# A change to a kernel

A Trainium2 kernel in Tile. Each change is traced through the code before it is run; then its result is given, and at the end why.

## The kernel

This version passes the check below. Parts that the changes do not touch are left out, as marked.

~~~python
from contextlib import ExitStack
import concourse.bass as bass
import concourse.tile as tile
from concourse import mybir
from concourse.bass import ds
from concourse.masks import make_identity
from concourse._compat import with_exitstack
F32 = mybir.dt.float32
F32R = mybir.dt.float32r
BF16 = mybir.dt.bfloat16
I32 = mybir.dt.int32
I16 = mybir.dt.int16
AF = mybir.ActivationFunctionType
OP = mybir.AluOpType
AX = mybir.AxisListType
PSUM = bass.MemoryType.PSUM
DRAM = bass.MemoryType.DRAM
# ... lines 18 to 22 left out
J = 18
S = J * 128
# ... lines 25 to 32 left out
):
    pool = ctx.enter_context(tc.tile_pool(name="flag", bufs=1))
    flag = pool.tile([1, 1], I32, name="flag")
# ... lines 36 to 49 left out
):
    nc = tc.nc
    N, D = x.shape
    E = src.shape[0]
    H, C1 = a_src1.shape
    HC = H * C1
    C2 = W2.shape[1]
    P = 125
    NB = N // P
    F = E // P
    NK1, NK2 = D // 128, HC // 128
    R1, R2 = HC + 2 * H, C2 + 2
    GB = 4
    NG = (NB + GB - 1) // GB
    assert NB * P == N and F * P == E and E >= S and NB <= 128
    const = ctx.enter_context(tc.tile_pool(name="const", bufs=1))
    dram = ctx.enter_context(tc.tile_pool(name="dram", bufs=1, space=DRAM))
    table1 = dram.tile([N, HC], F32, name="table1")
    table2 = dram.tile([N, C2], F32, name="table2")
# ... lines 69 to 75 stand in the diff
    make_identity(nc, ident)
    ident_b = const.tile([128, 128], BF16, name="ident_b")
    nc.vector.tensor_copy(ident_b, ident)
    ones_r = const.tile([1, P], F32R, name="ones_r")
    nc.vector.tensor_scalar(ones_r, ident[0:1, :P], 0.0, 1.0, op0=OP.mult, op1=OP.add)
    eps = const.tile([128, 1], F32, name="eps")
    nc.vector.memset(eps, EPS)
    iota_i = const.tile([128, 128], I32, name="iota_i")
    nc.gpsimd.iota(iota_i, pattern=[[1, 128]], base=0, channel_multiplier=0)
    iota_f = const.tile([128, 128], F32, name="iota_f")
    nc.vector.tensor_copy(iota_f, iota_i)
    node_i = const.tile([128, NB], I32, name="node_i")
    nc.gpsimd.iota(node_i, pattern=[[P, NB]], base=0, channel_multiplier=1)
    node_f = const.tile([128, NB], F32, name="node_f")
    nc.vector.tensor_copy(node_f, node_i)
    starts = const.tile([1, NB], I32, name="starts")
# ... lines 92 to 98 stand in the diff
    asad2 = const.tile([P, NB, 2], F32, name="asad2")
    def bcast(vec, n, parts=P):
        return bass.AP(tensor=vec.tensor, offset=vec.offset, ap=[[0, parts], [1, n]])
    def rows(t, b):
        return t[b * P:(b + 1) * P, :]
    def by_chunk(vec, pool, n, name):
        t = pool.tile([128, n], F32, name=name)
        nc.sync.dma_start(t, vec.rearrange("(k p) -> p k", p=128))
        return t
    def parts_of(vec, n, pool, name):
        v = pool.tile([1, n], F32, name=name + "_f")
        nc.sync.dma_start(v, vec[None, :])
        r = pool.tile([1, 2, n], F32R, name=name + "_r")
        nc.vector.tensor_copy(r[:, 0, :], v)
        nc.vector.tensor_sub(r[:, 1, :], v, r[:, 0, :].bitcast(F32))
# ... lines 114 to 133 stand in the diff
            d_i = ep.tile([P, F + 1], I32, name="d_i")
            nc.sync.dma_start(d_i[:, :F], dst.rearrange("(p f) -> p f", f=F))
            nc.sync.dma_start(d_i[:P - 1, F:], dst.rearrange("(p f) -> p f", f=F)[1:, 0:1])
            nc.sync.dma_start(d_i[P - 1:, F:], dst[E - 1:E][None, :])
            s_i = ep.tile([P, F], I32, name="s_i")
            nc.sync.dma_start(s_i, src.rearrange("(p f) -> p f", f=F))
            d_f = ep.tile([P, F + 1], F32, name="d_f")
            nc.vector.tensor_copy(d_f, d_i)
            d16 = ep.tile([P, F], I16, name="d16")
            nc.vector.tensor_copy(d16, d_f[:, :F])
            nc.sync.dma_start(dst16_d.rearrange("(p f) -> p f", f=F), d16)
            cnt = ep.tile([P, NB + 1], F32, name="cnt")
            less = ep.tile([P, NB, F], BF16, name="less")
            nc.vector.tensor_tensor(less, d_f[:, None, :F].to_broadcast([P, NB, F]),
                                    base_f[:P, :, None].to_broadcast([P, NB, F]), OP.is_lt)
            nc.vector.tensor_reduce(cnt[:, :NB], less, axis=AX.X, op=OP.add)
            down = ep.tile([P, F], F32, name="down")
            nc.vector.tensor_tensor(down, d_f[:, :F], d_f[:, 1:], OP.is_gt)
            nc.vector.tensor_reduce(cnt[:, NB:], down, axis=AX.X, op=OP.add)
# ... lines 153 to 159 left out
            nc.vector.tensor_scalar(st_f, tot[:, :NB], float(E - S), None, op0=OP.min)
# ... lines 161 to 163 left out
            nc.vector.tensor_scalar(bad[:, NB - 1:NB], tot[:, NB - 1:NB], float(E - S), None, op0=OP.is_lt)
            nc.vector.tensor_sub(bad[:, :NB - 1], tot[:, 1:NB], tot[:, :NB - 1])
            nc.vector.tensor_scalar(bad[:, :NB - 1], bad[:, :NB - 1], float(S), None, op0=OP.is_gt)
            flag_f = ep.tile([1, 1], F32, name="flag_f")
            nc.vector.tensor_reduce(flag_f, bad, axis=AX.X, op=OP.max)
            nc.vector.tensor_copy(flag, flag_f)
            s_f = ep.tile([P, F], F32, name="s_f")
            nc.vector.tensor_copy(s_f, s_i)
            _, lo = divided(ep, s_f, [P, F], "sl")
# ... lines 173 to 183 stand in the diff
                wd = ep.tile([128, 128], I32, name="wd", bufs=2)
                ws = ep.tile([128, 128], I32, name="ws", bufs=2)
                for k in range(n):
                    st = start_of(b0 + k)
                    nc.sync.dma_start(wd[k * J:(k + 1) * J, :],
                                      dst[ds(st, S)].rearrange("(j p) -> j p", p=128))
# ... lines 190 to 195 stand in the diff
                    pt = pe.tile([128, 512], F32, name="pe")
                    nc.tensor.transpose(pt[:, :n * J], tf[:n * J, :], ident[:n * J, :n * J])
                    nc.vector.tensor_copy(to[:, b0 * J:(b0 + n) * J], pt[:, :n * J])
            nc.vector.tensor_tensor(rel_s.rearrange("p (b j) -> p b j", j=J),
                                    dst_s.rearrange("p (b j) -> p b j", j=J),
                                    base_f[:, :, None].to_broadcast([128, NB, J]), OP.subtract)
            nc.vector.tensor_copy(idx_s, src_s)
            q, _ = divided(ep, src_s, [128, NB * J], "sh")
            nc.vector.tensor_copy(hi_s, q)
            nc.vector.memset(keep, 0.0)
            nc.vector.tensor_tensor(keep[:NB, 1:S], k16[:, 1:], k16[:, :S - 1], OP.is_equal)
# ... lines 207 to 217 stand in the diff
            nc.sync.dma_start(ab, bcast(a, heads * cols, 128))
            for k in range(nk):
                t = tmp.tile([128, heads, cols], F32, name="at" + tags, tag=tags + "t")
                nc.gpsimd.tensor_tensor(t.rearrange("p h c -> p (h c)"), w[:, k, :heads * cols], ab, OP.mult)
# ... lines 222 to 238 stand in the diff
            tc.tile_pool(name="pd1", bufs=1, space=PSUM) as pp:
        w1 = wp.tile([128, NK1, R1], F32, name="w1")
        for k in range(NK1):
            nc.scalar.dma_start(w1[:, k, :HC], W1[k * 128:(k + 1) * 128, :])
        fold(dp, "f1", w1, NK1, H, C1, a_src1, a_dst1)
        f = R1 // 3
        hT = None
# ... lines 246 to 252 stand in the diff
            nc.sync.dma_start(xt, rows(x, b))
            mu, rstd = norm_stats(dp, xt, D)
            nc.vector.tensor_scalar(xt, xt, mu, rstd, op0=OP.subtract, op1=OP.mult)
            o = (b % GB) * P
            for k0 in range(0, NK1, 3):
                pt = pp.tile([128, 4, 128], F32, name="pt", bufs=2)
                for k in range(3):
                    nc.tensor.transpose(pt[:, k, :P], xt[:, (k0 + k) * 128:(k0 + k + 1) * 128], ident[:P, :P])
                nc.scalar.activation(hT[:, k0:k0 + 3, o:o + P], pt[:, :3, :P], AF.Relu)
            row = dp.tile([P, HC], F32, name="row")
            for i in range(3):
                pm = pp.tile([P, 512], F32, name="pm", bufs=4)
                for k in range(NK1):
                    nc.tensor.matmul(pm[:, :f], hT[:, k, o:o + P], w1[:, k, i * f:(i + 1) * f],
                                     start=(k == 0), stop=(k == NK1 - 1))
                n = min(f, HC - i * f)
                nc.scalar.activation(row[:, i * f:i * f + n], pm[:, :n], AF.Copy)
                if n < f:
                    nc.vector.tensor_copy(asad1[:, b, :], pm[:, n:f])
# ... lines 272 to 278 stand in the diff
        with tc.tile_pool(name="so", bufs=1) as so:
            own = so.tile([128, J, V, NB], F32, name="own")
            with tc.tile_pool(name="sb", bufs=2) as sb:
                part = sb.tile([P, 3, NB * V], BF16, name="part", bufs=1)
                rest = sb.tile([P, NB * V], F32, name="rest", bufs=1)
                flat = asad.rearrange("p b v -> p (b v)")
                nc.vector.tensor_copy(part[:, 0, :], flat)
                nc.vector.tensor_sub(rest, flat, part[:, 0, :])
                nc.vector.tensor_copy(part[:, 1, :], rest)
                nc.vector.tensor_sub(part[:, 2, :], rest, part[:, 1, :])
                tabs = sb.tile([P, 3, heads, NB], BF16, name="tabs", bufs=1)
                tabd = sb.tile([P, NB, 3, V], BF16, name="tabd", bufs=1)
                for i in range(3):
                    v = part[:, i, :].rearrange("p (b v) -> p b v", v=V)
                    nc.vector.tensor_copy(tabs[:, i], v[:, :, :heads].rearrange("p b h -> p h b"))
                    nc.vector.tensor_copy(tabd[:, :, i, :], v)
                for b in range(NB):
                    st = start_of(b)
                    bd = sb.tile([128, S], I16, name="bd", bufs=1)
                    nc.sync.dma_start(bd, dst16_d[ds(st, S)][None, :].to_broadcast([128, S]))
                    bs = sb.tile([128, S], I16, name="bs", bufs=1)
                    nc.sync.dma_start(bs, slo16_d[ds(st, S)][None, :].to_broadcast([128, S]))
                    ohd = sb.tile([128, S], BF16, name="ohd")
                    nc.vector.tensor_scalar(ohd, bd, node_f[:, b:b + 1], None, op0=OP.is_equal)
                    ohs = sb.tile([128, S], BF16, name="ohs")
                    nc.vector.tensor_scalar(ohs, bs, node_f[:, 0:1], None, op0=OP.is_equal)
                    ohh = sb.tile([128, J, NB], F32, name="ohh")
                    nc.vector.tensor_tensor(
                        ohh, iota_f[:, None, :NB].to_broadcast([128, J, NB]),
                        hi_s[:, b * J:(b + 1) * J, None].to_broadcast([128, J, NB]), OP.is_equal)
                    pick = sb.tile([128, J, heads, NB], F32, name="pick")
                    for j0 in range(0, J, G):
                        n = min(G, J - j0)
                        pq = pp.tile([128, 512], F32, name="pq", bufs=5)
# ... lines 313 to 317 left out
                        nc.vector.tensor_tensor(
                            pick[:, j0:j0 + n], q,
                            ohh[:, j0:j0 + n, None, :].to_broadcast([128, n, heads, NB]), OP.mult)
                    nc.vector.tensor_reduce(al[:, :, :, b], pick, axis=AX.X, op=OP.add)
                    pd = pp.tile([128, J, 3, V], F32, name="pd", bufs=1)
# ... lines 323 to 325 left out
                    nc.vector.tensor_reduce(own[:, :, :, b], pd.rearrange("p j t v -> p j v t"),
                                            axis=AX.X, op=OP.add)
# ... lines 328 to 330 left out
            with tc.tile_pool(name="sr", bufs=1) as sr:
                xs = sr.tile([R, S], F32, name="xs")
                fw = sr.tile([R, S], F32, name="fw")
                bw = sr.tile([R, S], F32, name="bw")
                eo = sr.tile([128, J, heads, NB], F32, name="eo")
                m = sr.tile([128, J, heads, NB], F32, name="m")
                s = sr.tile([128, J, heads, NB], F32, name="s")
                a_s, a_d = own[:, :, :heads, :], own[:, :, heads:, :]
                def to_rows(t):
                    for j0 in range(0, J, 4):
                        n = min(4, J - j0)
                        pq = pp.tile([128, 512], F32, name="pq", bufs=5)
# ... lines 343 to 345 left out
                        nc.scalar.activation(xs[:, j0 * 128:(j0 + n) * 128], pq[:R, :n * 128], AF.Copy)
                def to_slots(t, then):
                    for j0 in range(0, J, G):
                        n = min(G, J - j0)
                        pq = pp.tile([128, 512], F32, name="pq", bufs=5)
# ... lines 351 to 354 left out
                to_rows(al)
                nc.vector.tensor_tensor_scan(fw, pen[:R, 0:S], xs, 0.0, op0=OP.add, op1=OP.max)
                nc.vector.tensor_tensor_scan(bw[:, ::-1], pen[:R, 1:S + 1][:, ::-1], xs[:, ::-1], 0.0,
# ... lines 358 to 362 left out
                nc.vector.tensor_add(al, al, a_d)
                nc.vector.scalar_tensor_tensor(fl(al), fl(al), SLOPE, fl(al), op0=OP.mult, op1=OP.max)
                nc.vector.tensor_sub(al, al, m)
                nc.scalar.activation(al, al, AF.Exp)
                nc.vector.tensor_add(eo, a_s, a_d)
                nc.vector.scalar_tensor_tensor(fl(eo), fl(eo), SLOPE, fl(eo), op0=OP.mult, op1=OP.max)
                nc.vector.tensor_sub(eo, eo, m)
                nc.scalar.activation(eo, eo, AF.Exp)
                to_rows(al)
                nc.vector.tensor_tensor_scan(fw, keep[:R, 0:S], xs, 0.0, op0=OP.mult, op1=OP.add)
                nc.vector.tensor_tensor_scan(bw[:, ::-1], keep[:R, 1:S + 1][:, ::-1], xs[:, ::-1], 0.0,
                                             op0=OP.mult, op1=OP.add)
                nc.vector.tensor_add(fw, fw, bw)
                nc.vector.tensor_sub(fw, fw, xs)
                to_slots(fw, lambda js, p: nc.vector.tensor_add(s[:, js], p, eo[:, js]))
# ... lines 378 to 392 stand in the diff
        todo = iter(())
        for b in range(NB):
# ... lines 395 to 401 stand in the diff
                                     start=(k == 0), stop=False)
            for j in range(J):
                c = b * J + j
                g = gp.tile([128, width], F32R, name="g", bufs=ahead)
                gf = g.bitcast(F32)
# ... lines 407 to 414 stand in the diff
                        cs = slice(h * cols, (h + 1) * cols)
                        a = al[:, j, h, b:b + 1]
                        nc.scalar.activation(hi[:, cs], gf[:, cs], AF.Copy, scale=a)
                        nc.vector.scalar_tensor_tensor(g[:, cs], gf[:, cs], a, hi[:, cs].bitcast(F32),
                                                       op0=OP.mult, op1=OP.subtract)
                    for t in (hi, g):
                        for i in range(2):
                            nc.tensor.matmul(pa[:, i, :f], oh[:, :P], t[:, i * f:(i + 1) * f],
                                             start=False, stop=(j == J - 1 and t is g))
                else:
                    w = gp.tile([128, heads, P], F32, name="w", bufs=4)
                    for h in range(heads):
                        a = al[:, j, h, b:b + 1]
                        if heads == 1:
                            nc.vector.tensor_scalar(w[:, h, :], iota_f[:, :P], rel_s[:, c:c + 1], a,
                                                    op0=OP.is_equal, op1=OP.mult)
                        else:
                            nc.scalar.activation(w[:, h, :], oh[:, :P].bitcast(F32), AF.Copy, scale=a)
# ... lines 433 to 449 stand in the diff
        for _ in todo:
# ... lines 451 to 464 stand in the diff
                nc.sync.dma_start(h0[:, :, :nb * P], h0T_d[gi][:, :, :nb * P])
                for half in range(2):
                    rt = wp.tile([128, GB, NK2 // 2, P], F32, name="rt", bufs=2)
                    for mi in range(NK2 // 2):
                        mm = half * (NK2 // 2) + mi
                        pm = pr.tile([128, 512], F32, name="pr", bufs=2)
                        for k in range(NK1):
                            nc.tensor.matmul(pm[:, :nb * P], wr1[:, k, mm * 128:(mm + 1) * 128],
                                             h0[:, k, :nb * P], start=(k == 0), stop=(k == NK1 - 1))
                        nc.scalar.activation(rt[:, :nb, mi, :], pm[:, :nb * P].rearrange("p (b n) -> p b n", n=P),
                                             AF.Identity, bias=br1_c[:, mm:mm + 1])
# ... lines 476 to 478 left out
        with tc.tile_pool(name="w2", bufs=1) as wp, tc.tile_pool(name="g1", bufs=1) as gp, \
                tc.tile_pool(name="e1", bufs=2) as ep, tc.tile_pool(name="pg1", bufs=1, space=PSUM) as pp:
            w2 = wp.tile([128, NK2, R2], F32, name="w2")
            for k in range(NK2):
                nc.scalar.dma_start(w2[:, k, :C2], W2[k * 128:(k + 1) * 128, :])
            b1_r = parts_of(b1, HC, wp, "b1")
            g1_c = by_chunk(g1, wp, NK2, "g1_c")
            be1_c = by_chunk(be1, wp, NK2, "be1_c")
            fold(wp, "f2", w2, NK2, 1, C2, a_src2, a_dst2)
# ... lines 488 to 501 stand in the diff
                        nc.scalar.activation(hT[:, k0 + k, :], pt[:, k, :P], AF.Relu,
                                             bias=be1_c[:, k0 + k:k0 + k + 1], scale=g1_c[:, k0 + k:k0 + k + 1])
                    nc.vector.tensor_add(hT[:, k0:k0 + 4, :], hT[:, k0:k0 + 4, :], rt[:, k0:k0 + 4, :])
                yield
                nc.sync.dma_start(h1T_d[b], hT)
                row = ep.tile([P, C2], F32, name="row2")
                halves = [(0, 384), (384, R2 - 384)]
                pms = [pp.tile([P, 512], F32, name=f"p2{i}", bufs=1) for i in range(2)]
                for k in range(NK2):
                    yield
                    for pm, (o, n) in zip(pms, halves):
                        nc.tensor.matmul(pm[:, :n], hT[:, k, :], w2[:, k, o:o + n],
                                         start=(k == 0), stop=(k == NK2 - 1))
                yield
                for pm, (o, n) in zip(pms, halves):
                    nc.scalar.activation(row[:, o:o + 384], pm[:, :384], AF.Copy)
# ... lines 518 to 527 stand in the diff
            for k in range(NK2):
                nc.scalar.dma_start(wr2[:, k, :], Wr2[k * 128:(k + 1) * 128, :])
            ball = wp.tile([P, C2], F32, name="ball")
            nc.sync.dma_start(ball, bcast(br2, C2))
# ... lines 532 to 567 stand in the diff
    tc: tile.TileContext,
    x, src, dst,
    W1, a_src1, a_dst1, b1, g1, be1, Wr1, br1,
    W2, a_src2, a_dst2, b2, g2, be2, Wr2, br2,
    out,
):
    nc = tc.nc
    N, D = x.shape
    E = src.shape[0]
    H, C1 = a_src1.shape
    HC = H * C1
    C2 = W2.shape[1]
    P = 125
    NB = N // P
    NT = E // P
    TB = 5
    KB = NT // TB
    CR = NT // TB
    assert NB * P == N and NT * P == E and KB * TB == NT and NB <= P and CR <= 128
    R1, R2 = HC + H, C2 + 4
    NK1, NK2 = D // 128, HC // 128
# ... lines 589 to 591 left out
    const = ctx.enter_context(tc.tile_pool(name="const", bufs=1))
    state = ctx.enter_context(tc.tile_pool(name="state", bufs=1))
    dram = ctx.enter_context(tc.tile_pool(name="dram", bufs=1, space=DRAM))
    table1 = dram.tile([N, R1], F32, name="table1")
    table2 = dram.tile([N, R2], F32, name="table2")
    res1_d = dram.tile([N, HC], F32, name="res1_d")
    res2_d = dram.tile([N, C2], F32, name="res2_d")
    items_d = dram.tile([2, NI], I16, name="items_d")
    ident = const.tile([128, 128], F32, name="ident")
    make_identity(nc, ident)
    eps = const.tile([128, 1], F32, name="eps")
    nc.vector.memset(eps, EPS)
    iota_i = const.tile([P, P], I32, name="iota_i")
    nc.gpsimd.iota(iota_i, pattern=[[1, P]], base=0, channel_multiplier=0)
    iota_f = const.tile([P, P], F32, name="iota_f")
    nc.vector.tensor_copy(iota_f, iota_i)
    base_f = const.tile([P, NB], F32, name="base_f")
    nc.vector.tensor_scalar(base_f, iota_f[:, :NB], float(P), None, op0=OP.mult)
    acc = state.tile([P, NB * R1], F32, name="acc")
    mx_all = state.tile([P, NB * H], F32, name="mx_all")
    s_all = state.tile([P, NB * H], F32, name="s_all")
    ad_all = state.tile([P, NB * H], F32, name="ad_all")
    dst_all = state.tile([P, NT + TB], F32, name="dst_all")
    src_all = state.tile([P, NT + TB], I32, name="src_all")
    items = state.tile([1, 2 * NI], I16, name="items")
    count = state.tile([1, 1], I32, name="count")
    def bcast(vec, n, parts=P):
        return bass.AP(tensor=vec.tensor, offset=vec.offset, ap=[[0, parts], [1, n]])
    def rows(t, b):
        return t[b * P:(b + 1) * P, :]
    def edges_prologue():
        with tc.tile_pool(name="ep", bufs=1) as ep, tc.tile_pool(name="epp", bufs=1, space=PSUM) as epp:
            mnmx = ep.tile([CR, 2, TB], F32, name="mnmx")
            for name, v, all_ in (("d", dst, dst_all), ("s", src, src_all)):
                vi = ep.tile([CR, TB, P], I32, name="vi")
# ... lines 627 to 629 left out
                pt = epp.tile([P, NT], F32, name="pt" + name)
                for c in range(TB):
                    nc.tensor.transpose(pt[:, c * CR:(c + 1) * CR], vf[:, c, :], ident[:CR, :CR])
                nc.vector.memset(all_[:, NT:], -1 if name == "d" else 0)
                nc.vector.tensor_copy(all_[:, :NT], pt)
                if name == "d":
                    nc.vector.tensor_reduce(mnmx[:, 0, :], vf, axis=AX.X, op=OP.min)
                    nc.vector.tensor_reduce(mnmx[:, 1, :], vf, axis=AX.X, op=OP.max)
            pr = epp.tile([NB, 2, 512], F32, name="pr")
            for m in range(2):
                for c in range(TB):
                    nc.tensor.transpose(pr[:, m, c * CR:(c + 1) * CR],
                                        mnmx[:, m, c:c + 1].to_broadcast([CR, NB]), ident[:CR, :CR])
            node_i = ep.tile([NB, 1], I32, name="node_i")
# ... lines 644 to 647 left out
            nc.vector.tensor_scalar(n1, n0, float(P - 1), None, op0=OP.add)
            ti = ep.tile([NB, NT], I32, name="ti")
# ... lines 650 to 653 left out
            nc.vector.tensor_scalar(rel, pr[:, 0, :NT], n1, None, op0=OP.is_le)
            nc.vector.scalar_tensor_tensor(rel, pr[:, 1, :NT], n0, rel, op0=OP.is_ge, op1=OP.mult)
# ... lines 656 to 658 left out
            nc.vector.tensor_scalar(t2, tf, -1.0, float(NT), op0=OP.mult, op1=OP.add)
            nc.vector.tensor_mul(cand[:, 1, :], t2, rel)
            ends = ep.tile([NB, 2], F32, name="ends")
            nc.vector.tensor_reduce(ends, cand, axis=AX.X, op=OP.max)
            lo = ep.tile([NB, 2], F32, name="lo")
            nc.vector.tensor_scalar(lo[:, 0:1], ends[:, 1:2], -1.0, float(NT), op0=OP.mult, op1=OP.add)
            nc.vector.tensor_sub(lo[:, 1:2], ends[:, 0:1], lo[:, 0:1])
            steps = ep.tile([NB, KB], F32, name="steps")
            nc.vector.tensor_scalar(steps, tf[:, :KB], float(TB), lo[:, 1:2], op0=OP.mult, op1=OP.is_lt)
            nblk = ep.tile([NB, 1], F32, name="nblk")
            nc.vector.tensor_reduce(nblk, steps, axis=AX.X, op=OP.add)
            bi = ep.tile([NB, NB], I32, name="bi")
            nc.gpsimd.iota(bi, pattern=[[1, NB]], base=0, channel_multiplier=-1)
            tri = ep.tile([NB, 2, NB], F32, name="tri")
            nc.vector.tensor_scalar(tri[:, 0, :], bi, 0.0, None, op0=OP.is_ge)
            nc.vector.tensor_scalar(tri[:, 1, :], bi, 0.0, None, op0=OP.is_gt)
            nblk_b = ep.tile([NB, P], F32, name="nblk_b")
            nc.vector.tensor_copy(nblk_b, nblk.to_broadcast([NB, P]))
            lo_b = ep.tile([NB, P], F32, name="lo_b")
            nc.vector.tensor_copy(lo_b, lo[:, 0:1].to_broadcast([NB, P]))
# ... lines 679 to 684 left out
            ii = ep.tile([P, NIK], I32, name="ii")
# ... lines 686 to 688 left out
            i_b = i_f[:, :, None].to_broadcast([P, NIK, NB])
            past = ep.tile([P, NIK, NB], F32, name="past")
            nc.vector.tensor_tensor(past, i_b, o[:, 0:1, :].to_broadcast([P, NIK, NB]), OP.is_ge)
            res = ep.tile([P, 2, NIK], F32, name="res")
            nc.vector.tensor_reduce(res[:, 0, :], past, axis=AX.X, op=OP.add)
            sel = ep.tile([P, NIK, NB], F32, name="sel")
            nc.vector.tensor_tensor(sel, i_b, o[:, 1:2, :].to_broadcast([P, NIK, NB]), OP.is_ge)
            nc.vector.tensor_sub(sel, sel, past)
            first = ep.tile([P, 1, NB], F32, name="first")
            nc.vector.scalar_tensor_tensor(first[:, 0, :], o[:, 1, :], -float(TB), o[:, 2, :],
                                           op0=OP.mult, op1=OP.add)
            nc.vector.tensor_mul(sel, sel, first.to_broadcast([P, NIK, NB]))
            nc.vector.tensor_reduce(res[:, 1, :], sel, axis=AX.X, op=OP.add)
            nc.vector.scalar_tensor_tensor(res[:, 1, :], i_f, float(TB), res[:, 1, :],
                                           op0=OP.mult, op1=OP.add)
            nc.vector.tensor_scalar(res[:, 0, :], res[:, 0, :], float(NB - 1), None, op0=OP.min)
            nc.vector.tensor_scalar(res[:, 1, :], res[:, 1, :], float(NT - 1), 0.0, op0=OP.min, op1=OP.max)
            resi = ep.tile([P, 2, NIK], I16, name="resi")
# ... lines 707 to 709 left out
    def fold(pool, tmp, tags, w, nk, heads, cols, a_s, a_d, name):
        wa = pool.tile([128, nk, 2 * heads], F32, name=name)
        for m, a in ((0, a_s), (1, a_d)):
            ab = tmp.tile([128, heads * cols], F32, name=name + "b", tag=tags[0])
            nc.sync.dma_start(ab, bcast(a, heads * cols, 128))
            for k in range(nk):
                t = tmp.tile([128, heads, cols], F32, name=name + "t", tag=tags[1])
                nc.gpsimd.tensor_tensor(t.rearrange("p h c -> p (h c)"), w[:, k, :], ab, OP.mult)
                nc.vector.tensor_reduce(wa[:, k, m * heads:(m + 1) * heads], t, axis=AX.X, op=OP.add)
        return wa
    def norm_stats(pool, z, n):
        f = n // 2
        st = pool.tile([P, 2, 6], F32, name="bn_st")
        for i in range(2):
            nc.vector.bn_stats(st[:, i, :], z[:, i * f:(i + 1) * f])
        mv = pool.tile([P, 2], F32, name="bn_mv")
        nc.vector.bn_aggr(mv, st)
        sd = pool.tile([P, 1], F32, name="bn_sd")
        nc.scalar.activation(sd, mv[:, 1:2], AF.Sqrt, bias=eps[:P])
        rstd = pool.tile([P, 1], F32, name="bn_rs")
        nc.vector.reciprocal(rstd, sd)
        return mv[:, 0:1], rstd
    def transposed(pool, psum, z, nk, func):
        zT = pool.tile([128, nk, P], F32, name="zT")
        for k0 in range(0, nk, 4):
            n = min(4, nk - k0)
            pt = psum.tile([128, 4, 128], F32, name="p_t", bufs=2)
            for k in range(n):
                nc.tensor.transpose(pt[:, k, :P], z[:, (k0 + k) * 128:(k0 + k + 1) * 128], ident[:P, :P])
            nc.scalar.activation(zT[:, k0:k0 + n, :], pt[:, :n, :P], func)
        return zT
    def dense(pool, psum, b, zT, nk, w, wa, wr, br_b, heads, cols, R, table, res_d):
        width = heads * cols
# ... lines 743 to 755 left out
        for i in range(2):
            pm = psum.tile([P, 512], F32, name="p_m", bufs=5)
            for k in range(nk):
                nc.tensor.matmul(pm[:, :f], zT[:, k, :], w[:, k, i * f:(i + 1) * f],
                                 start=(k == 0), stop=(k == nk - 1))
            nc.scalar.activation(row[:, i * f:(i + 1) * f], pm[:, :f], AF.Copy)
        nc.sync.dma_start(rows(table, b), row)
        for i in range(2):
            cs = slice(i * f, (i + 1) * f)
            rt = pool.tile([P, f], F32, name="rt")
            pm = psum.tile([P, 512], F32, name="p_m", bufs=5)
            for k in range(nk):
                nc.tensor.matmul(pm[:, :f], zT[:, k, :], wr[:, k, cs],
                                 start=(k == 0), stop=(k == nk - 1))
            nc.vector.tensor_add(rt, pm[:, :f], br_b[:, cs])
            nc.sync.dma_start(rows(res_d, b)[:, cs], rt)
    def attend(heads, cols, R, table):
        width = heads * cols
        f = width // 2
        n_items = nc.values_load(count[0:1, 0:1], min_val=0, max_val=NI)
        def item(iv, m):
            at = ds(iv, 1) if m == 0 else ds(iv + NI, 1)
            return nc.values_load(items[0:1, at], engines=[DVE], min_val=0,
                                  max_val=(NB if m == 0 else NT) - 1)
        with tc.tile_pool(name="gp", bufs=1) as gp, tc.tile_pool(name="lw", bufs=2) as lw, \
                tc.tile_pool(name="lp", bufs=1, space=PSUM) as lp:
            gs = [gp.tile([P, TB, R], F32, name=f"g{i}") for i in range(2)]
            def load(pipe, iv):
                b, t0 = item(iv, 0), item(iv, 1)
                rel = pipe.intermediate_tile([P, TB], F32, name="rel")
                nc.vector.tensor_tensor(rel, dst_all[:, ds(t0, TB)],
                                        base_f[:, ds(b, 1)].to_broadcast([P, TB]), OP.subtract)
                idx = pipe.intermediate_tile([P, TB], I32, name="idx")
                nc.vector.tensor_copy(idx, src_all[:, ds(t0, TB)])
                g = gs[pipe.idx_to_use]
                for j in range(TB):
                    nc.gpsimd.indirect_dma_start(
                        out=g[:, j, :], out_offset=None, in_=table[:, :],
                        in_offset=bass.IndirectOffsetOnAxis(ap=idx[:, j:j + 1], axis=0))
                return rel, idx
            def weigh(pipe, iv, loaded):
                rel, _ = loaded
                g = gs[pipe.idx_to_use]
                b = item(iv, 0)
                hs = ds(b * heads, heads)
                oh = pipe.intermediate_tile([P, TB, P], F32, name="oh")
                nc.vector.tensor_tensor(oh, iota_f[:, None, :].to_broadcast([P, TB, P]),
                                        rel[:, :, None].to_broadcast([P, TB, P]), OP.is_equal)
                pen = lw.tile([P, TB, P], F32, name="pen")
                nc.vector.tensor_scalar(pen, oh, -1.0, BIG, op0=OP.add, op1=OP.mult)
                po = lp.tile([P, 8, 128], F32, name="po")
                for j in range(TB):
                    nc.tensor.transpose(po[:, j, :P], oh[:, j, :], ident[:P, :P])
                ohT = lw.tile([P, TB, P], F32, name="ohT")
                nc.scalar.activation(ohT, po[:, :TB, :P], AF.Copy)
# ... lines 811 to 851 left out
            def add(pipe, iv, weighed):
                oh, r, ex = weighed
                g = gs[pipe.idx_to_use]
                b = item(iv, 0)
                ps = lp.tile([P, heads], F32, name="ps")
# ... lines 857 to 874 left out
    with tc.tile_pool(name="w1", bufs=1) as wp, tc.tile_pool(name="d1", bufs=2) as dp:
# ... lines 876 to 880 left out
        with tc.tile_pool(name="wr1", bufs=1) as wrp, tc.tile_pool(name="pd1", bufs=1, space=PSUM) as pp:
# ... lines 882 to 887 left out
            for b in range(NB):
                xt = dp.tile([P, D], F32, name="xt", bufs=3)
                nc.sync.dma_start(xt, rows(x, b))
                mu, rstd = norm_stats(dp, xt, D)
# ... lines 892 to 899 left out
    with tc.tile_pool(name="wr2", bufs=1) as wp, tc.tile_pool(name="d2", bufs=2) as dp, \
            tc.tile_pool(name="pd2", bufs=1, space=PSUM) as pp:
# ... lines 902 to 913 left out
        for b in range(NB):
# ... lines 915 to 922 left out
            mu, rstd = norm_stats(dp, z, HC)
# ... lines 924 to 930 left out
    with tc.tile_pool(name="v3", bufs=1) as wp, tc.tile_pool(name="d3", bufs=3) as dp:
# ... lines 932 to 937 left out
        for b in range(NB):
            rt = dp.tile([P, C2], F32, name="r2t")
            nc.sync.dma_start(rt, rows(res2_d, b))
            xt = dp.tile([P, C2], F32, name="x2t")
# ... lines 942 to 945 left out
            mu, rstd = norm_stats(dp, z, C2)
# ... lines 947 to 968 left out
    for i, (shape, dtype) in enumerate(_OUTS):
# ... lines 970 to 976 left out
~~~

## The check

Each version is built for the chip and then run in the instruction-level simulator with its race detector on. The run must end, and the outputs must be finite and agree with the reference within bounds. A version can fail by a data race, a semaphore race, a deadlock, NaN or inf, wrong values, a read of memory that it has not written, or a refusal by the build. The simulator fills memory that was never written with NaN and refuses most reads of bytes that still belong to an earlier tile. Tile gives a tile its slot at its first write; tiles of one tag take their slots in the order in which the code first writes them, while other ready work may be reordered; a deadlock over slots is found when the kernel is built. The race detector takes semaphore waits and drains, with what follows from them, as order. Queue order serves between TensorE's matmuls and transposes, except in the row-tile case below; on another engine it does not order a compute instruction's write after an earlier compute instruction's read, whatever the distance. It also counts as data races, when nothing orders them, two engines on one PSUM bank and 32-partition quadrant, reads included; two matmuls from different row tiles of one tiling mode into one bank and quadrant; and two Pool instructions in which different Q7 cores both read or both write the same 16 partitions, the cores being counted from each operand's start partition. A wait on an engine's compute instruction covers its earlier compute instructions. Most reads of SBUF or PSUM bytes last written under another tensor's name are refused, padding included.

## Change 1, to the kernel above

~~~diff
--- before.py
+++ after.py
@@ -69,7 +69,8 @@
     h0T_d = dram.tile([NG, 128, NK1, GB * P], F32, name="h0T_d")
     r1T_d = dram.tile([NB, 128, NK2, P], F32, name="r1T_d")
     h1T_d = dram.tile([NB, 128, NK2, P], F32, name="h1T_d")
-    xr_d = dram.tile([N, C2], F32, name="xr_d")
+    alo1_d = dram.tile([128 * NB * J, H + 1], F32, name="alo1_d")
+    alo2_d = dram.tile([128 * NB * J, 2], F32, name="alo2_d")
     dst16_d = dram.tile([E], I16, name="dst16_d")
     slo16_d = dram.tile([E], I16, name="slo16_d")
     ident = const.tile([128, 128], F32, name="ident")
@@ -92,7 +93,8 @@
     rel_s = const.tile([128, NB * J], F32, name="rel_s")
     idx_s = const.tile([128, NB * J], I32, name="idx_s")
     hi_s = const.tile([128, NB * J], F32, name="hi_s")
-    last_s = const.tile([128, J, NB], F32, name="last_s")
+    dst_s = const.tile([128, NB * J], F32, name="dst_s")
+    at_last = const.tile([128, NB], I32, name="at_last")
     keep = const.tile([H * NB, S + 2], BF16, name="keep")
     pen = const.tile([H * NB, S + 2], BF16, name="pen")
     asad1 = const.tile([P, NB, 2 * H], F32, name="asad1")
@@ -114,20 +116,20 @@
         return r
     def start_of(b):
         return nc.values_load(starts[0:1, b:b + 1], engines=[SP], min_val=0, max_val=E - S)
-    def divided(pool, v, shape, name):
+    def divided(pool, v, shape, name, by=P):
         t = pool.tile(shape, F32, name=name + "t")
-        nc.vector.tensor_scalar(t, v, 1.0 / P, -0.5 + 0.5 / P, op0=OP.mult, op1=OP.add)
+        nc.vector.tensor_scalar(t, v, 1.0 / by, -0.5 + 0.5 / by, op0=OP.mult, op1=OP.add)
         ti = pool.tile(shape, I32, name=name + "i")
         nc.vector.tensor_copy(ti, t)
         q = pool.tile(shape, F32, name=name + "q")
         nc.vector.tensor_copy(q, ti)
-        nc.vector.scalar_tensor_tensor(t, q, -float(P), v, op0=OP.mult, op1=OP.add)
+        nc.vector.scalar_tensor_tensor(t, q, -float(by), v, op0=OP.mult, op1=OP.add)
         up = pool.tile(shape, F32, name=name + "u")
-        nc.vector.tensor_scalar(up, t, float(P), None, op0=OP.is_ge)
+        nc.vector.tensor_scalar(up, t, float(by), None, op0=OP.is_ge)
         nc.vector.tensor_add(q, q, up)
         nc.vector.tensor_scalar(up, t, 0.0, None, op0=OP.is_lt)
         nc.vector.tensor_sub(q, q, up)
-        nc.vector.scalar_tensor_tensor(t, q, -float(P), v, op0=OP.mult, op1=OP.add)
+        nc.vector.scalar_tensor_tensor(t, q, -float(by), v, op0=OP.mult, op1=OP.add)
         return q, t
     def edge_list(pe):
         with tc.tile_pool(name="el", bufs=1) as ep:
@@ -173,11 +175,11 @@
             l16 = ep.tile([P, F], I16, name="l16")
             nc.vector.tensor_copy(l16, lo)
             nc.sync.dma_start(slo16_d.rearrange("(p f) -> p f", f=F), l16)
-    def windows(pe, pk):
+    def windows(pe):
         per = 126 // J
         with tc.tile_pool(name="wn", bufs=1) as ep:
             k16 = ep.tile([NB, S], I16, name="k16")
-            dst_s = ep.tile([128, NB * J], F32, name="dst_s")
+            upto = ep.tile([128, NB], F32, name="upto")
             src_s = ep.tile([128, NB * J], F32, name="src_s")
             for b0 in range(0, NB, per):
                 n = min(per, NB - b0)
@@ -190,6 +192,11 @@
                     nc.sync.dma_start(ws[k * J:(k + 1) * J, :],
                                       src[ds(st, S)].rearrange("(j p) -> j p", p=128))
                     nc.sync.dma_start(k16[b0 + k:b0 + k + 1, :], dst16_d[ds(st, S)][None, :])
+                    bd = ep.tile([128, S], I16, name="bdw")
+                    nc.sync.dma_start(bd, dst16_d[ds(st, S)][None, :].to_broadcast([128, S]))
+                    le = ep.tile([128, S], BF16, name="le", bufs=2)
+                    nc.vector.tensor_scalar(le, bd, node_f[:, b0 + k:b0 + k + 1], None, op0=OP.is_le)
+                    nc.scalar.activation(le, le, AF.Copy, accum_out=upto[:, b0 + k:b0 + k + 1])
                 for t, to in ((wd, dst_s), (ws, src_s)):
                     tf = ep.tile([128, 128], F32, name="tf", bufs=2)
                     nc.vector.tensor_copy(tf[:n * J, :], t[:n * J, :])
@@ -207,11 +214,12 @@
             for h in range(1, H):
                 nc.sync.dma_start(keep[h * NB:(h + 1) * NB, :], keep[:NB, :])
             nc.vector.tensor_scalar(pen, keep, -1.0, BIG, op0=OP.add, op1=OP.mult)
-            pl = pk.tile([128, J, 32], BF16, name="pk")
-            for j in range(J):
-                nc.tensor.transpose(pl[:, j, :NB], keep[:NB, 1 + j * 128:1 + (j + 1) * 128],
-                                    ident_b[:NB, :NB])
-            nc.vector.tensor_scalar(last_s, pl[:, :, :NB], -1.0, 1.0, op0=OP.mult, op1=OP.add)
+            nc.vector.tensor_scalar(upto, upto, -1.0, 0.0, op0=OP.add, op1=OP.max)
+            jj, pp_ = divided(ep, upto, [128, NB], "ul", 128)
+            nc.vector.tensor_scalar(pp_, pp_, float(NB * J), None, op0=OP.mult)
+            nc.vector.tensor_add(pp_, pp_, jj)
+            nc.vector.scalar_tensor_tensor(pp_, iota_f[:, :NB], float(J), pp_, op0=OP.mult, op1=OP.add)
+            nc.vector.tensor_copy(at_last, pp_)
     def fold(tmp, tags, w, nk, heads, cols, a_s, a_d):
         for m, a in ((0, a_s), (1, a_d)):
             ab = tmp.tile([128, heads * cols], F32, name="ab" + tags, tag=tags + "a")
@@ -222,17 +230,23 @@
                 o = heads * cols + m * heads
                 nc.vector.tensor_reduce(w[:, k, o:o + heads], t, axis=AX.X, op=OP.add)
     def norm_stats(pool, z, n):
+        for _ in norm_steps(pool, z, n):
+            pass
+        return norm_steps.found
+    def norm_steps(pool, z, n):
         f = n // 2
         st = pool.tile([P, 2, 6], F32, name="bn_st")
         for i in range(2):
             nc.vector.bn_stats(st[:, i, :], z[:, i * f:(i + 1) * f])
         mv = pool.tile([P, 2], F32, name="bn_mv")
         nc.vector.bn_aggr(mv, st)
+        yield
         sd = pool.tile([P, 1], F32, name="bn_sd")
         nc.scalar.activation(sd, mv[:, 1:2], AF.Sqrt, bias=eps[:P])
+        yield
         rstd = pool.tile([P, 1], F32, name="bn_rs")
         nc.vector.reciprocal(rstd, sd)
-        return mv[:, 0:1], rstd
+        norm_steps.found = mv[:, 0:1], rstd
     base_f = const.tile([128, NB], F32, name="base_f")
     nc.vector.tensor_scalar(base_f, iota_f[:, :NB], float(P), None, op0=OP.mult)
     with tc.tile_pool(name="w1", bufs=1) as wp, tc.tile_pool(name="d1", bufs=2) as dp, \
@@ -246,7 +260,7 @@
         for b in range(NB):
             if b == 4:
                 edge_list(pp)
-                windows(pp, pp)
+                windows(pp)
             if b % GB == 0:
                 hT = dp.tile([128, NK1, GB * P], F32, name="hT")
             xt = dp.tile([P, D], F32, name="xt", bufs=3)
@@ -272,7 +286,7 @@
             nc.sync.dma_start(rows(table1, b), row)
             if b % GB == GB - 1 or b == NB - 1:
                 nc.sync.dma_start(h0T_d[b // GB][:, :, :o + P], hT[:, :, :o + P])
-    def softmax(heads, asad, al, alo, pp):
+    def softmax(heads, asad, al, alo_d, pp):
         V = 2 * heads
         G = 512 // (heads * NB)
         G = min(G, 6 if J % 6 == 0 and heads == 1 else G)
@@ -378,15 +392,12 @@
                 nc.vector.tensor_scalar(s, s, 1e-16, None, op0=OP.add)
                 nc.vector.reciprocal(s, s)
                 nc.vector.tensor_mul(al, al, s)
-                nc.vector.tensor_mul(eo, eo, s)
-                nc.vector.tensor_tensor(eo, eo, last_s[:, :, None, :].to_broadcast([128, J, heads, NB]), OP.mult)
-                to = alo.rearrange("p b j c -> p j c b")
-                nc.scalar.activation(to[:, :, :heads, :], eo, AF.Copy)
-                nc.vector.tensor_tensor(to[:, :, heads:V, :], eo, to[:, :, :heads, :].bitcast(F32), OP.subtract)
-                nc.scalar.activation(to[:, :, V, :], last_s, AF.Copy)
-                nc.scalar.activation(to[:, :, V + 1, :], last_s, AF.Copy)
-    def sums(heads, cols, table, al, alo, bias, split, ahead, gp, pp, end):
-        V = 2 * heads
+                alo = sr.tile([128, NB, J, heads + 1], F32, name="alo")
+                nc.vector.tensor_tensor(alo.rearrange("p b j c -> p j c b")[:, :, :heads, :], eo, s, OP.mult)
+                nc.scalar.activation(alo[:, :, :, heads], dst_s.rearrange("p (b j) -> p b j", j=J), AF.Copy)
+                nc.sync.dma_start(alo_d.rearrange("(p r) c -> p r c", p=128),
+                                  alo.rearrange("p b j c -> p (b j) c"))
+    def sums(heads, cols, table, al, alo_d, bias, split, ahead, gp, pp, end):
         width = heads * cols
         f = width // 2
         n = min(cols, f)
@@ -395,7 +406,7 @@
             own = gp.tile([P, width], F32, name="own", bufs=2)
             nc.sync.dma_start(own, rows(table, b))
             pa = pp.tile([P, 2, 512], F32, name="pa", bufs=2)
-            ps = pp.tile([P, V + 2], F32, name="ps", bufs=1)
+            ao = gp.tile([128, heads + 1], F32, name="ao", bufs=2)
             for i in range(2):
                 for k in range(2):
                     nc.tensor.matmul(pa[:, i, :f], ones_r, bias[:, k, i * f:(i + 1) * f],
@@ -407,8 +418,13 @@
                 nc.gpsimd.indirect_dma_start(
                     out=gf, out_offset=None, in_=table[:, :],
                     in_offset=bass.IndirectOffsetOnAxis(ap=idx_s[:, c:c + 1], axis=0))
-                oh = gp.tile([128, 128], F32R, name="oh", bufs=8)
-                nc.vector.tensor_scalar(oh, iota_f, rel_s[:, c:c + 1], None, op0=OP.is_equal)
+                if j == 2:
+                    nc.gpsimd.indirect_dma_start(
+                        out=ao, out_offset=None, in_=alo_d[:, :],
+                        in_offset=bass.IndirectOffsetOnAxis(ap=at_last[:, b:b + 1], axis=0))
+                if split(j) or heads > 1:
+                    oh = gp.tile([128, 128], F32R, name="oh", bufs=8)
+                    nc.vector.tensor_scalar(oh, iota_f, rel_s[:, c:c + 1], None, op0=OP.is_equal)
                 if split(j):
                     hi = gp.tile([128, width], F32R, name="hi", bufs=4)
                     for h in range(heads):
@@ -433,17 +449,14 @@
                     for o in range(0, width, n):
                         nc.tensor.matmul(pa[:, o // f, o % f:o % f + n], w[:, o // cols, :], gf[:, o:o + n],
                                          start=False, stop=(j == J - 1 and (o + n) % f == 0))
-                nc.tensor.matmul(ps, oh[:, :P], alo[:, b, j, :], start=(j == 0), stop=(j == J - 1))
                 next(todo, None)
-            pc = gp.tile([P, V + 2], F32, name="pc", bufs=2)
-            nc.vector.tensor_copy(pc, ps)
-            ao = gp.tile([P, heads], F32, name="ao", bufs=2)
-            nc.vector.tensor_add(ao, pc[:, :heads], pc[:, heads:V])
-            nc.vector.tensor_scalar(pc[:, V:V + 1], pc[:, V:V + 1], -1.0, 1.0, op0=OP.mult, op1=OP.add)
-            nc.vector.tensor_scalar(ao, ao, pc[:, V:V + 1], None, op0=OP.add)
+            iso = gp.tile([P, 1], F32, name="iso", bufs=2)
+            nc.vector.tensor_tensor(iso, ao[:P, heads:], node_f[:P, b:b + 1], OP.not_equal)
+            aw = gp.tile([P, heads], F32, name="aw", bufs=2)
+            nc.vector.tensor_scalar(aw, ao[:P, :heads], iso, None, op0=OP.max)
             z = gp.tile([P, width], F32, name="z", bufs=2)
             for o in range(0, width, n):
-                nc.vector.scalar_tensor_tensor(z[:, o:o + n], own[:, o:o + n], ao[:, o // cols:o // cols + 1],
+                nc.vector.scalar_tensor_tensor(z[:, o:o + n], own[:, o:o + n], aw[:, o // cols:o // cols + 1],
                                                pa[:, o // f, o % f:o % f + n], op0=OP.mult, op1=OP.add)
             todo = end(b, z)
             next(todo)
@@ -451,14 +464,13 @@
             pass
     with tc.tile_pool(name="m1", bufs=1) as mp:
         al1 = mp.tile([128, J, H, NB], F32, name="al1")
-        alo1 = mp.tile([128, NB, J, 2 * H + 2], F32R, name="alo1")
         with tc.tile_pool(name="wr1", bufs=1) as wp, tc.tile_pool(name="pr1", bufs=1, space=PSUM) as pr, \
                 tc.tile_pool(name="ps1", bufs=1, space=PSUM) as pp:
             wr1 = wp.tile([128, NK1, HC], F32, name="wr1")
             for k in range(NK1):
                 nc.scalar.dma_start(wr1[:, k, :], Wr1[k * 128:(k + 1) * 128, :])
             br1_c = by_chunk(br1, wp, NK2, "br1_c")
-            softmax(H, asad1, al1, alo1, pp)
+            softmax(H, asad1, al1, alo1_d, pp)
             for gi in range(NG):
                 nb = min(GB, NB - gi * GB)
                 h0 = wp.tile([128, NK1, GB * P], F32, name="h0", bufs=2)
@@ -488,14 +500,16 @@
             def end1(b, z):
                 rt = ep.tile([128, NK2, P], F32, name="r1t")
                 nc.sync.dma_start(rt, r1T_d[b])
-                mu, rstd = norm_stats(ep, z, HC)
+                yield from norm_steps(ep, z, HC)
+                mu, rstd = norm_steps.found
                 nc.vector.tensor_scalar(z, z, mu, rstd, op0=OP.subtract, op1=OP.mult)
-                yield
-                yield
+                for _ in range(3):
+                    yield
                 hT = ep.tile([128, NK2, P], F32, name="h1T")
                 for k0 in range(0, NK2, 4):
                     yield
-                    pt = pp.tile([128, 4, 128], F32, name="pt", bufs=1)
+                    yield
+                    pt = pp.tile([128, 4, 128], F32, name="pt", bufs=2)
                     for k in range(4):
                         nc.tensor.transpose(pt[:, k, :P], z[:, (k0 + k) * 128:(k0 + k + 1) * 128], ident[:P, :P])
                     for k in range(4):
@@ -518,10 +532,10 @@
                     if n > 384:
                         nc.vector.tensor_copy(asad2[:, b, :], pm[:, 384:n])
                 nc.sync.dma_start(rows(table2, b), row)
-            sums(H, C1, table1, al1, alo1, b1_r, lambda j: j % 3 != 1, 9, gp, pp, end1)
+            sums(H, C1, table1, al1, alo1_d, b1_r, lambda j: j % 9 not in (2, 7), 12, gp, pp, end1)
     with tc.tile_pool(name="m2", bufs=1) as mp:
         al2 = mp.tile([128, J, 1, NB], F32, name="al2")
-        alo2 = mp.tile([128, NB, J, 4], F32R, name="alo2")
+        xrs = mp.tile([P, NB, C2], F32, name="xrs")
         with tc.tile_pool(name="wr2", bufs=1) as wp, tc.tile_pool(name="pr2", bufs=1, space=PSUM) as pr, \
                 tc.tile_pool(name="ps2", bufs=1, space=PSUM) as pp:
             wr2 = wp.tile([128, NK2, C2], F32, name="wr2")
@@ -532,36 +546,33 @@
             be2_b = wp.tile([P, C2], F32, name="be2_b")
             nc.sync.dma_start(be2_b, bcast(be2, C2))
             nc.vector.tensor_add(ball, ball, be2_b)
-            softmax(1, asad2, al2, alo2, pp)
+            softmax(1, asad2, al2, alo2_d, pp)
             for b in range(NB):
                 h1 = wp.tile([128, NK2, P], F32, name="h1", bufs=3)
                 nc.sync.dma_start(h1, h1T_d[b])
                 xt = wp.tile([P, D], F32, name="x2t", bufs=3)
                 nc.sync.dma_start(xt, rows(x, b))
                 nc.gpsimd.tensor_tensor(xt, xt, ball, OP.add)
-                xr = wp.tile([P, C2], F32, name="xr", bufs=3)
                 for i in range(2):
                     pm = pr.tile([P, 512], F32, name="pr", bufs=2)
                     for k in range(NK2):
                         nc.tensor.matmul(pm[:, :384], h1[:, k, :], wr2[:, k, i * 384:(i + 1) * 384],
                                          start=(k == 0), stop=(k == NK2 - 1))
-                    nc.vector.tensor_add(xr[:, i * 384:(i + 1) * 384], pm[:, :384], xt[:, i * 384:(i + 1) * 384])
-                nc.sync.dma_start(rows(xr_d, b), xr)
+                    nc.vector.tensor_add(xrs[:, b, i * 384:(i + 1) * 384], pm[:, :384], xt[:, i * 384:(i + 1) * 384])
         with tc.tile_pool(name="w3", bufs=1) as wp, tc.tile_pool(name="g2", bufs=1) as gp, \
                 tc.tile_pool(name="e2", bufs=2) as ep, tc.tile_pool(name="pg2", bufs=1, space=PSUM) as pp:
             b2_r = parts_of(b2, C2, wp, "b2")
             g2_b = wp.tile([P, C2], F32, name="g2_b")
             nc.sync.dma_start(g2_b, bcast(g2, C2))
             def end2(b, z):
-                xr = ep.tile([P, C2], F32, name="xr2")
-                nc.sync.dma_start(xr, rows(xr_d, b))
-                mu, rstd = norm_stats(ep, z, C2)
+                yield from norm_steps(ep, z, C2)
+                mu, rstd = norm_steps.found
                 nc.vector.tensor_scalar(z, z, mu, rstd, op0=OP.subtract, op1=OP.mult)
                 nc.vector.tensor_mul(z, z, g2_b)
-                nc.vector.tensor_add(z, z, xr)
+                nc.vector.tensor_add(z, z, xrs[:, b, :])
                 nc.scalar.dma_start(rows(out, b), z)
                 yield
-            sums(1, C2, table2, al2, alo2, b2_r, lambda j: j % 3 == 1, 16, gp, pp, end2)
+            sums(1, C2, table2, al2, alo2_d, b2_r, lambda j: j % 3 == 1, 16, gp, pp, end2)
 @with_exitstack
 def any_order(
     ctx: ExitStack,
~~~

### Trace

1. The diff, in order.
   - DRAM: `xr_d` goes; `alo1_d` [128·NB·J, H+1] and `alo2_d` [128·NB·J, 2] come.
   - Const: `last_s` goes; `dst_s` moves in from `ep`; `at_last` (int32) is new.
   - `divided` takes `by`.
   - `windows` loses `pk`, adds `bdw`, `le`, `upto`, and derives `at_last`; the `pl` transposes go.
   - `norm_stats` becomes a wrapper around the generator `norm_steps`, which has two yields.
   - `softmax` writes `alo` (pool `sr`) and DMAs it to `alo_d`.
   - `sums` drops `ps`/`pc`, gathers `ao` at j == 2, and makes `oh` conditional; `iso` and `aw` are new.
   - `end1`: new yields, and `pt` bufs 1→2. `ahead` goes 9→12, with a new `split`.
   - Layer 2: `xrs` in SBUF replaces the DRAM trip; `end2` uses `norm_steps`.

2. Sizes that the printed lines fix. J = 18, S = 2304, P = 125. Column halves of 384 give C2 = 768. The `k0` loop steps 4 with `range(4)` inside, so NK2 is a multiple of 4. `pa` [P, 2, 512] caps HC at 1024. `R1 = HC + 2H` must equal 3f. Pool `ps1`/`pr1` holds 5 `pq`, 1 `pd` and 2 `pr`, which is 8 banks, so `pd` (18·3·2H fp32) must fit one bank and H ≤ 4. HC = 1024 with H = 4 gives 1032 = 3·344. HC = 512 would need H = 2 and 516 = 3·172, which one or two chunks would nearly serve; three chunks point to HC = 1024, NK2 = 8. The inputs are not printed, so this stays an inference.

3. Is the slot number right? `le` is 1 where dst ≤ node, and `accum_out` sums it over S in fp32. The Trainium skill's page on activation tables says the accumulator adds the fp32 results along the free dimension, so bf16 output does not round the count. For upto = 300: 299 → jj = 2, remainder 43. `divided` with 128: v = 127 gives 0.992 − 0.496 = 0.496, which rounds to 0; v = 0 gives −0.496, also 0. Both are right.

4. Does the row formula match the store? The store has row = p·(NB·J) + b·J + j. `at_last` = pp_·NB·J + jj + b·J. They are equal, and the largest is 128·NB·J − 1, in bounds and below 2^24. Partitions 125 to 127 count up to at most S, so their index is in bounds too, and their `ao` rows are not read.

5. Does a node without edges get weight 1? The gathered dst differs (or slot 0 is taken), `iso` = 1, and the gathered share is eo/s, at most about 1, so `max` gives 1. A present node has iso = 0 and keeps its share. The values agree with the old `ao + 1 − count`.

6. `alo` bytes: `[:, :, :heads, :]` of the "p j c b" view covers columns 0 to heads−1, and the ACT copy from `dst_s` fills column `heads`. `dst_s` is written for every b0 group in `windows`. All of `alo_d` is written before the gather, and it is a pool tile, so the dependency is tracked.

7. PSUM in `pg1`: before, `pa` 4, `ps` 1, `pt` 1 and `p20`/`p21` 2 make 8. After: 4 + 0 + 2 + 2 = 8. It fits.

8. SBUF with HC = 1024: `g` grows by 3·4096 = 12288 B while `alo1` frees NB·18·10·4, 11520 B for NB = 16. The `sums` pools of layer 1 sum to roughly 180 KB, clear of about 208 KiB. `xrs` takes NB·3072 B, 48 KiB at NB = 16, in a phase with smaller tiles. No shortage shows, though NB is not printed.

9. `oh` is now made only if `split(j) or heads > 1`. Its users are the split branch and `heads > 1` activations; the heads == 1 branch reads `iota_f`. No use lacks its tile.

10. Does the generator `end1` still finish inside the next block? Its statements run only when `next` is called. Yields with NK2 = 8: `norm_steps` 2; `for _ in range(3)` 3; the `k0` loop 2 trips × 2 = 4; one before `nc.sync.dma_start(h1T_d[b], hT)`; the `k` loop 8; one before the row copies. Sum: 2+3+4+1+8+1 = 19. Before the change it was 2+2+1+8+1 = 14.

11. Calls: `next(todo)` after `todo = end(b, z)` reaches yield 1. The following block calls `next(todo, None)` once per j, 18 times, reaching yields 2 to 19. By hand: j = 0 reaches yield 2 (after the Sqrt), j = 8 reaches yield 10 (before the `h1T_d` store), j = 9 issues that store and stops at yield 11, j = 16 stops at yield 18, and j = 17 runs the k = 7 matmuls and stops at yield 19. The code behind yield 19 needs one more call.

12. Is there another call? The hunks cover the whole start of the b loop up to the bias matmul, and the whole tail from `next(todo, None)` to `next(todo)`. Neither holds one. `for _ in todo:` stands after the b loop and drains only the last block. At the end of block b+1, `todo = end(b, z)` overwrites the suspended generator, which Python discards without emitting anything.

13. What is lost for b = 0 … NB−2: `nc.scalar.activation(row[:, o:o + 384], pm[:, :384], AF.Copy)`, `nc.vector.tensor_copy(asad2[:, b, :], pm[:, 384:n])` and `nc.sync.dma_start(rows(table2, b), row)`. No other printed line writes `asad2` or `table2` in this path.

14. Who reads first? `softmax(1, asad2, ...)` begins with `flat = asad.rearrange(...)` and `nc.vector.tensor_copy(part[:, 0, :], flat)`, covering every b. `asad2` lies in `const`, held to the end, so its bytes for b < NB−1 were never written and hold NaN fill. Later `table2` rows are gathered unwritten as well.

15. Remaining place: `end2` has 3 yields against 1 + 18 calls, so it finishes. `norm_steps.found` is read directly after `yield from`, with no other call between.

16. Weighing: the gather, index and PSUM changes close. The yield count does not: 19 yields meet 19 advances, and the tail of `end1` needs a twentieth. With NK2 = 8 this is certain on every schedule; with NK2 = 4 the count would be 13 and harmless. The forecast is that layer 2 reads never-written `asad2`.

Verdict before the run: it reads memory that it has not written, or goes out of bounds (chance of passing: 8 in 100).

### Result

The version read memory that it had not written, or went out of bounds.

~~~text
RuntimeError: Attempt to read data for sbuf tensor asad2_101 (id: 24) accessed memory that's partially uninitialized
~~~

## Trying a fix

Steps 12 to 14 found this fault. The message's `asad2_101` is the `asad2` that step 14 sees read, and "partially uninitialized" fits step 13: only the last block is drained. The line at fault is `for _ in range(3):`; one yield fewer lets the tail run at j = 17.

~~~diff
--- before.py
+++ after.py
@@ -504,5 +504,5 @@
                 mu, rstd = norm_steps.found
                 nc.vector.tensor_scalar(z, z, mu, rstd, op0=OP.subtract, op1=OP.mult)
-                for _ in range(3):
+                for _ in range(2):
                     yield
                 hT = ep.tile([128, NK2, P], F32, name="h1T")
~~~

With the likely NK2 = 8, `end1` has 18 yields against 1 + 18 advances, so the nineteenth runs the row copies, the `asad2` copy and the `table2` store for every block; the last is still drained. No tile, bank or byte is added, and the order stays the same. The risk is a second fault hidden in layer 2: the `ao` gather, the `xrs` space or the left-out lines. Steps 3 to 8 found none there, so a pass is likely. Chance of passing: 88 in 100.

The patched version passed the check.

The run confirms that dropping one yield is enough; the patched version was not run on a chip. The patch cures the fault, since the missing instructions are emitted again. It gives up one of the three waiting slots after the normalisation. The count has no spare advance left. "the order stays the same" is not exact: what follows those yields in `end1` is emitted one slot earlier.

## Why change 1 failed

The rule is Python's: a suspended generator whose variable is reassigned emits nothing more, so its code after the last yield needs one advance more than there are yields. It comes from the code; the refusal to read unwritten bytes is the checker's. Before the change, 14 yields met 19 advances. A chip would be harmed too: the program itself lacks the writes, and layer 2 would use stale bytes (not run).

The trace in hindsight. The forecast of the trace was right. Steps 10 to 13 decided it, and step 14 found the unwritten read; these hold. Step 2 inferred HC = 1024 and NK2 = 8 from PSUM and column limits, since the shapes are not printed; the result supports NK2 = 8, because NK2 = 4 gives 13 yields and no loss. Its H = 4 is less fixed: H = 1 also fits the printed limits, with 1026 = 3·342. Step 8 gave "roughly 180 KB" without a shown sum and took NB = 16 as an example; the patched version passed, so the build did not refuse it for space. The gather, the row index and the `xrs` buffer needed no further change for the check.

To carry over. When a change adds yields to a generator that emits instructions, count its yields against the advances it gets before its variable is reassigned; code behind the last yield needs one more advance than there are yields, or a drain, or it is never emitted.
